# A change to a kernel

A Trainium2 kernel in raw Bass. Each change is traced through the code before it is run; then its result is given, and at the end why.

## The inputs

The reference program's inputs, by name, type and shape:

~~~text
x: float32 [12500, 128]
src: int32 [200000]
dst: int32 [200000]
edge_attr_64: float32 [200000, 64]
edge_weight1: float32 [200000, 1]
L0_gnn_u: float32 [8, 32]
L0_gnn_W1a: float32 [192, 128]
L0_gnn_b1a: float32 [128]
L0_gnn_W1b: float32 [128, 128]
L0_gnn_b1b: float32 [128]
L0_gnn_W2a: float32 [256, 128]
L0_gnn_b2a: float32 [128]
L0_gnn_W2b: float32 [128, 128]
L0_gnn_b2b: float32 [128]
L1_gnn_lin0_w: float32 [128, 128]
L1_gnn_lin0_b: float32 [128]
L1_gnn_lin1_w: float32 [128, 128]
L1_gnn_lin1_b: float32 [128]
L1_gnn_conv_w: float32 [3, 128, 128]
L1_gnn_conv_b: float32 [3, 128]
L1_gnn_bn_gamma: float32 [3, 128]
L1_gnn_bn_beta: float32 [3, 128]
L1_gnn_bn_mean: float32 [3, 128]
L1_gnn_bn_var: float32 [3, 128]
~~~

## The kernel

This version passes the check below. Parts that the changes do not touch are left out, as marked.

~~~python
from contextlib import ExitStack
import numpy as np
import concourse.bass as bass
from concourse import mybir
ALU = mybir.AluOpType
ACT = mybir.ActivationFunctionType
AXX = mybir.AxisListType.X
F32 = mybir.dt.float32
I32 = mybir.dt.int32
I16 = mybir.dt.int16
P = 128
FEATURES = 128
EDGE_FEATURES = 64
TILES = 8
EDGES = TILES * P
HALF = TILES // 2
CHUNK = 512
QUARTERS = CHUNK // P
LEAD = P - EDGE_FEATURES
WINDOW = LEAD + P
STEP = P
TABLES = 4
EPS = 1e-5
LAYERS = 3
GROUPS = [range(q, min(q + 3, TILES)) for q in range(0, TILES, 3)]
ZEROS = 1536
EARLY = 4
RING = 4
def sizes(nodes, edges):
# ... lines 30 to 37 stand in the diff
    ROWW = FEATURES + 1
    TROWS = NP + P
    p_table = nc.dram_tensor("p_table", [NP, FEATURES], F32, kind="Internal").ap()
    g_tables = [nc.dram_tensor(f"g_table{k}", [NP, FEATURES], F32, kind="Internal").ap() for k in range(2)]
    assert NP < 1 << 15
    index16 = nc.dram_tensor("index16", [SUPERS, 2, EDGES], I16, kind="Internal").ap()
    x1_rows = nc.dram_tensor("x1_rows", [NP, FEATURES], F32, kind="Internal").ap()
    dinv_row = nc.dram_tensor("dinv_row", [1, NP], F32, kind="Internal").ap()
    sums = [nc.dram_tensor(f"sums{k}", [TROWS, ROWW], F32, kind="Internal").ap() for k in range(TABLES)]
    whole = ExitStack()
    with whole:
        def sb(name, shape, dt=F32):
            return whole.enter_context(nc.sbuf_tensor(name, shape, dt))
        sem = lambda name: whole.enter_context(nc.semaphore(name))
        carrier = sem("carrier")
        acc = sb("acc", [P, NP])
        dinv = sb("dinv", [P, NP])
# ... lines 55 to 57 left out
        iota_w = sb("iota_w", [P, WINDOW])
# ... lines 59 to 74 left out
        lin1b_r = sb("lin1b_r", [P, FEATURES])
        cols = sb("cols", [P, 2 + 5 * LAYERS])
        bn_s = sb("bn_s", [P, LAYERS])
        bn_b = sb("bn_b", [P, LAYERS])
        bn_t = sb("bn_t", [P, LAYERS])
        bn_d = sb("bn_d", [P, LAYERS])
        first_i = sb("first_i", [1, SUPERS], I32)
# ... lines 82 to 98 stand in the diff
    squares = [(t["w1b"], ins["W1b"]),
               (t["w2x"], ins["W2a"][0:FEATURES, :]), (t["w2g"], ins["W2a"][FEATURES:, :]),
               (t["w2b"], ins["W2b"]), (t["lin0"], ins["lin0_w"]), (t["lin1"], ins["lin1_w"])]
    REST = 16 * (len(squares) + len(rows) + 3)
    SUPERS = index16.shape[0]
    rounds = [(n, min(P, SUPERS - n)) for n in range(0, SUPERS, P)]
    flat = TROWS * (FEATURES + 1) // P
    pieces = [(table, at, min(ZEROS, flat - at)) for table in sums for at in range(0, flat, ZEROS)]
    with ExitStack() as ctx:
        def sb(name, shape, dt=F32):
            return ctx.enter_context(nc.sbuf_tensor(name, shape, dt))
        xc, pr = sb("xc", [P, 2, CHUNK]), sb("pr", [P, 2, QUARTERS, FEATURES])
        whole_index, short_index = sb("whole_index", [P, 2, EDGES], I32), sb("short_index", [P, 2, EDGES], I16)
# ... lines 112 to 119 stand in the diff
        x_in = [sem(f"x_in{b}") for b in range(2)]
        stored = [sem(f"p_stored{b}") for b in range(2)]
        index_in, shortened, index_stored = sem("whole_index_in"), sem("shortened"), sem("index_stored")
        dst_in, steps, reduced = sem("dst_all_in"), sem("wide_steps"), sem("wide_reduced")
        zeroed, cleared = sem("zeroed"), sem("cleared")
        made, multiplied, biased = sem("made"), sem("multiplied"), sem("biased")
        bn, turned, copied, joined = sem("bn"), sem("w_turned"), sem("w_copied"), sem("w_joined")
        turned_w = sb("turned_w", [P, 2, FEATURES])
        ps_w = ctx.enter_context(nc.psum_tensor("ps_w", [P, 2, FEATURES], F32))
        block = ctx.enter_context(nc.Block())
        @block.sync
        def _(sp):
            sp.dma_start(w1x[:, :], ins["W1a"][0:FEATURES, :]).then_inc(weights_in, 16)
            sp.dma_start(b1a_r[:, :], ins["b1a"].rearrange("(a n) -> a n", a=1).to_broadcast([P, FEATURES])).then_inc(weights_in, 16)
            for b in range(2):
                sp.sem_inc(stored[b], 16)
            with sp.Fori(0, NCHUNK // 2) as i:
                for b in range(2):
                    c = i * 2 + b
                    sp.wait_ge(multiplied, c + 1)
                    sp.dma_start(xc[:, b, :], ins["xT"][:, bass.ds(c * CHUNK, CHUNK)]).then_inc(x_in[b], 16)
        @block.gpsimd
        def _(pool):
            nc.gpsimd.memset(ident[:, :], 0.0).then_inc(made, 1)
            nc.gpsimd.memset(triangle[:, :], 1.0).then_inc(made, 1)
            nc.gpsimd.memset(ones[:, :], 1.0)
            nc.gpsimd.memset(t["eps"][:, :], EPS)
            pool.wait_ge(made, 2)
            nc.gpsimd.affine_select(out=ident[:, :], in_=ident[:, :], compare_op=ALU.not_equal, fill=1.0, base=0,
                                    pattern=[[-1, P]], channel_multiplier=1).then_inc(made, 1)
            nc.gpsimd.affine_select(out=triangle[:, :], in_=triangle[:, :], compare_op=ALU.is_ge, fill=0.0, base=0,
                                    pattern=[[-1, P]], channel_multiplier=1).then_inc(made, 1)
            nc.gpsimd.iota(t["iota_w"][:, :], pattern=[[1, WINDOW]], base=0, channel_multiplier=0,
                           allow_small_or_imprecise_dtypes=True).then_inc(made, 1)
            for j, offset in enumerate((-EDGE_FEATURES, LEAD, 0)):
                nc.gpsimd.iota(t["part_node"][:, j:j + 1], pattern=[[0, 1]], base=offset, channel_multiplier=1,
                               allow_small_or_imprecise_dtypes=True).then_inc(made, 1)
            nc.gpsimd.iota(t["starts"][:, :], pattern=[[STEP, NP // STEP]], base=0, channel_multiplier=0,
# ... lines 158 to 164 stand in the diff
                if j > EARLY:
                    pool.wait_ge(multiplied, 2 + (j - EARLY) * NCHUNK // (len(pieces) - EARLY))
                pool.dma_start(table.rearrange("(p a) c -> p (a c)", p=P)[:, at:at + width], dinv[:, 0:width]).then_inc(zeroed, 16)
            pool.wait_ge(steps, 6)
            nc.gpsimd.partition_all_reduce(most[:, :], beyond[:, :], P, bass.bass_isa.ReduceOp.max).then_inc(reduced, 1)
            pool.wait_ge(zeroed, 16 * len(pieces))
        @block.tensor
        def _(pe):
            pe.sem_inc(multiplied, 2)
            pe.wait_ge(weights_in, 32)
            with pe.Fori(0, NCHUNK // 2) as i:
                for b in range(2):
# ... lines 177 to 179 left out
                    for q in range(QUARTERS):
                        last = nc.tensor.matmul(ps[b][:, q, :], xc[:, b, q * P:(q + 1) * P], w1x[:, :], start=True, stop=True)
                    last.then_inc(multiplied, 1)
# ... lines 183 to 186 left out
            for j in range(2):
                last = nc.tensor.matmul(ps_w[:, j, :], turned_w[:, j, :], t["w2g"][:, :], start=True, stop=True)
            last.then_inc(joined, 1)
        @block.vector
        def _(dve):
            nc.vector.memset(dinv[:, 0:ZEROS], 0.0).then_inc(cleared, 1)
            dve.sem_inc(biased, 2)
            dve.wait_ge(dst_in, 32)
            nc.vector.tensor_tensor(place[:, :, :], dst_c[:, :, :], t["first"][:, :].unsqueeze(2).to_broadcast([P, SUPERS, TILES]),
                                    ALU.subtract).then_inc(steps, 1)
            dve.wait_ge(steps, 1)
            places = place[:, :, :].rearrange("p n t -> p (n t)")
            nc.vector.tensor_reduce(ends[:, 0:1], places, AXX, ALU.min).then_inc(steps, 1)
            nc.vector.tensor_reduce(ends[:, 1:2], places, AXX, ALU.max).then_inc(steps, 1)
            dve.wait_ge(steps, 3)
            nc.vector.tensor_scalar(ends[:, 2:3], ends[:, 0:1], -1.0, None, ALU.mult).then_inc(steps, 1)
# ... lines 203 to 214 stand in the diff
                    dve.wait_ge(index_stored, 16 * j)
                nc.vector.tensor_scalar(short_index[0:count, :, :], whole_index[0:count, :, :], 0.0, None, ALU.add).then_inc(shortened, 1)
            nc.vector.memset(dinv[:, ZEROS:], 0.0)
            conv_b, gamma, beta, mean, var = (t["cols"][:, 2 + LAYERS * j:2 + LAYERS * (j + 1)] for j in range(5))
            dve.wait_ge(bn, 1)
            nc.vector.reciprocal(t["bn_d"][:, :], t["bn_t"][:, :]).then_inc(bn, 1)
            dve.wait_ge(bn, 2)
            nc.vector.tensor_tensor(t["bn_s"][:, :], t["bn_d"][:, :], gamma, ALU.mult).then_inc(bn, 1)
            nc.vector.tensor_tensor(t["bn_t"][:, :], conv_b, mean, ALU.subtract).then_inc(bn, 1)
            dve.wait_ge(bn, 4)
            nc.vector.tensor_tensor(t["bn_d"][:, :], t["bn_t"][:, :], t["bn_s"][:, :], ALU.mult).then_inc(bn, 1)
            dve.wait_ge(bn, 5)
            nc.vector.tensor_tensor(t["bn_b"][:, :], t["bn_d"][:, :], beta, ALU.add)
            dve.wait_ge(weights_in, 32)
            with dve.Fori(0, NCHUNK // 2) as i:
                for b in range(2):
                    c = i * 2 + b
                    dve.wait_ge(multiplied, c + 3)
                    dve.wait_ge(stored[b], (i + 1) * 16)
                    nc.vector.tensor_tensor(pr[:, b, :, :], ps[b][:, :, :],
                                            b1a_r[:, :].unsqueeze(1).to_broadcast([P, QUARTERS, FEATURES]),
# ... lines 236 to 241 stand in the diff
            act.dma_start(t["first"][:, :], ins["first"].to_broadcast([P, SUPERS])).then_inc(dst_in, 16)
            act.dma_start(t["cols"][:, :], ins["cols"]).then_inc(rest_in, 16)
            for j, (n, count) in enumerate(rounds):
                if j > 0:
                    act.wait_ge(shortened, j)
                for part, name in enumerate(("src_flat", "dst_flat")):
                    act.dma_start(whole_index[0:count, part, :], ins[name].rearrange("a (n e) -> (a n) e", e=EDGES)[n:n + count, :]).then_inc(index_in, 16)
                act.wait_ge(shortened, j + 1)
                act.dma_start(index16[n:n + count, :, :], short_index[0:count, :, :]).then_inc(index_stored, 16)
            for tile, source in squares:
                act.dma_start(tile[:, :], source).then_inc(rest_in, 16)
            for tile, name in rows:
                act.dma_start(tile[:, :], ins[name].rearrange("(a n) -> a n", a=1).to_broadcast([P, FEATURES])).then_inc(rest_in, 16)
# ... lines 255 to 261 stand in the diff
                for b in range(2):
                    c = i * 2 + b
                    act.wait_ge(biased, c + 3)
                    act.dma_start(p_table[bass.ds(c * CHUNK, CHUNK), :].rearrange("(q p) n -> p q n", p=P),
                                  pr[:, b, :, :]).then_inc(stored[b], 16)
            act.wait_ge(turned, 1)
            nc.scalar.activation(turned_w[:, :, :], ps_w[:, :, :], ACT.Copy).then_inc(copied, 1)
# ... lines 269 to 271 left out
            for b in range(2):
                act.wait_ge(stored[b], 16 * (NCHUNK // 2 + 1))
            act.wait_ge(index_stored, 16 * len(rounds))
def each_way(eng, t, program):
    flag = eng.value_load(t["wide"][0:1, 0:1], min_val=0, max_val=1)
    with eng.If(flag):
        program(True)
    with eng.Else():
        program(False)
def visits(eng, wide, n, slot, windows, carrier):
    if not wide:
        yield n, slot, None
        return
    eng.sem_inc(carrier, 1)
    with eng.Fori(0, windows // 2) as v:
        for s in range(2):
            yield n * windows + v * 2 + s, s, v * 2 + s
def message_pass(nc, t, ins, p_table, index16, sums, SUPERS):
    dinv, ident, ones = t["dinv"], t["ident"], t["ones"]
    NP = dinv.shape[1]
    WINDOWS = NP // STEP
    carrier = t["carrier"]
    with ExitStack() as ctx:
        def sb(name, shape, dt=F32):
            return ctx.enter_context(nc.sbuf_tensor(name, shape, dt))
        index_b = sb("index_b", [P, 2, 2, EDGES], I16)
        src_c = sb("src_c", [P, 2, TILES], I32)
        mixed = sb("mixed", [P, 2, EDGES])
        mixed_w = sb("mixed_w", [P, 2, FEATURES])
        pick = sb("pick", [P, 2, EDGES])
# ... lines 302 to 307 left out
        same = sb("same", [P, 2, TILES, P])
        rank = sb("rank", [P, TILES])
        source = sb("source", [P, TILES])
        offset = sb("offset", [P, TILES])
        moved = sb("moved", [P, TILES])
        rows = sb("rows", [P, 2, TILES, FEATURES + 1])
        total = sb("total", [P, 2, TILES, FEATURES + 1])
        target = sb("target", [P, 2, TILES], I32)
        ps_rows = [ctx.enter_context(nc.psum_tensor(f"ps_rows{h}", [P, HALF, FEATURES], F32)) for h in range(2)]
        ps_total = [ctx.enter_context(nc.psum_tensor(f"ps_total{g}", [P, len(group), FEATURES + 1], F32)) for g, group in enumerate(GROUPS)]
        ps_degree = ctx.enter_context(nc.psum_tensor("ps_degree", [P, WINDOW], F32))
        sem = lambda name: ctx.enter_context(nc.semaphore(name))
# ... lines 320 to 325 left out
        same_ready, marked_ready, steps = sem("same_ready"), sem("marked_ready"), sem("steps")
# ... lines 327 to 329 left out
        added = [sem(f"added{k}") for k in range(TABLES)]
# ... lines 331 to 333 left out
        def _(sp):
            def program(wide):
                with sp.Fori(0, SUPERS // 2) as i:
                    for b in range(2):
                        n = i * 2 + b
                        sp.wait_ge(index_free, n + 1)
                        sp.dma_start(index_b[:, b, :, :], index16[bass.ds(n, 1), :, :].to_broadcast([P, 2, EDGES])).then_inc(index_in[b], 16)
                        sp.dma_start(src_c[:, b, :], ins["src_cols"][:, bass.ds(n * TILES, TILES)]).then_inc(index_in[b], 16)
                        sp.wait_ge(attr_free, n + 1)
                        sp.dma_start(mixed[0:EDGE_FEATURES, b, :], ins["attrT"][:, bass.ds(n * EDGES, EDGES)]).then_inc(attr_in[b], 16)
                        for m, s, w in visits(sp, wide, n, b, WINDOWS, carrier):
                            base = w * STEP if wide else sp.value_load(t["first_i"][0:1, bass.ds(n, 1)], min_val=0, max_val=NP - WINDOW)
                            sp.wait_ge(visited, m * 2 + 2)
                            if not wide:
                                sp.dma_start(mixed_w[lead, s, :], p_table[bass.ds(base, LEAD), :]).then_inc(window_in[s], 16)
                            sp.dma_start(window[:, s, :], p_table[bass.ds(base if wide else base + LEAD, P), :]).then_inc(window_in[s], 16)
# ... lines 350 to 353 left out
        def _(dve):
            def pick_out(wide, n, m, s, b, w):
                if wide:
                    nc.vector.tensor_scalar(nodes_w[:, s, 1:2], t["part_node"][:, 2:3], t["starts"][:, bass.ds(w, 1)], None, ALU.add).then_inc(nodes_ready, 1)
                else:
                    nc.vector.tensor_scalar(nodes_w[:, s, :], t["part_node"][:, 0:2], t["first"][:, bass.ds(n, 1)], None, ALU.add).then_inc(nodes_ready, 1)
                dve.wait_ge(nodes_ready, m + 1)
                dve.wait_ge(visited, m * 2 + 2)
                if not wide:
                    nc.vector.tensor_scalar(mixed[lead, s, :], index_b[lead, b, 1, :], nodes_w[lead, s, 0:1], 0.0, ALU.is_equal, ALU.add,
                                            accum_out=degree_c[lead, s, 0:1]).then_inc(picks_ready, 1)
                nc.vector.tensor_scalar(pick[:, s, :], index_b[:, b, 1, :], nodes_w[:, s, 1:2], 0.0, ALU.is_equal, ALU.add,
                                        accum_out=degree_c[:, s, 1:2]).then_inc(picks_ready, 1)
# ... lines 367 to 371 left out
            def compare_sources(n, b):
# ... lines 373 to 375 left out
                for q in range(TILES):
                    last = nc.vector.scalar_tensor_tensor(out=same[:, b, q, :], in0=index_b[:, b, 0, q * P:(q + 1) * P], scalar=source[:, q:q + 1],
# ... lines 378 to 391 left out
            def program(wide):
                with dve.Fori(0, SUPERS // 2) as i:
                    for b in range(2):
                        n = i * 2 + b
                        dve.wait_ge(index_in[b], (i + 1) * 32)
                        if not wide:
                            pick_out(wide, n, n, b, b, None)
                            spread_degrees(wide, n, b)
                        else:
                            dve.wait_ge(attr_free, n + 1)
                        compare_sources(n, b)
                        find_targets(n, b)
                        for m, s, w in visits(dve, wide, n, b, WINDOWS, carrier):
                            if wide:
                                pick_out(wide, n, m, s, b, w)
                                spread_degrees(wide, m, s)
                                add_degrees(wide, m, w * STEP)
                        dve.wait_ge(target_ready, n + 1)
                        dve.sem_inc(index_free, 1)
                        if not wide:
                            add_degrees(wide, n, dve.value_load(t["first_i"][0:1, bass.ds(n, 1)], min_val=0, max_val=NP - WINDOW))
# ... lines 413 to 416 left out
        def _(pe):
            def edges_of(h, q):
                return slice((h * HALF + q) * P, (h * HALF + q + 1) * P)
            def from_both(h, b):
                for q in range(HALF):
                    e = edges_of(h, q)
                    nc.tensor.matmul(ps_rows[h][:, q, :], mixed[:, b, e], mixed_w[:, b, :], start=True, stop=False)
                    last = nc.tensor.matmul(ps_rows[h][:, q, :], pick[:, b, e], window[:, b, :], start=False, stop=True)
# ... lines 425 to 429 left out
            def from_window(h, s):
                for q in range(HALF):
                    last = nc.tensor.matmul(ps_rows[h][:, q, :], pick[:, s, edges_of(h, q)], window[:, s, :],
# ... lines 433 to 440 left out
            def program(wide):
                with pe.Fori(0, SUPERS // 2) as i:
                    for b in range(2):
                        n = i * 2 + b
                        pe.wait_ge(attr_in[b], (i + 1) * 16)
                        if wide:
                            for h in range(2):
                                pe.wait_ge(rows_ready, n * 2 + h + 1)
                                from_attributes(h, b)
                        for m, s, w in visits(pe, wide, n, b, WINDOWS, carrier):
                            pe.wait_ge(window_in[s], (n * (WINDOWS // 2) + (w - s) // 2) * 16 + 16 if wide else i * 32 + 32)
                            pe.wait_ge(picks_ready, m + 1 if wide else m * 2 + 2)
                            for h in range(2):
                                if wide:
                                    from_window(h, s)
                                else:
                                    pe.wait_ge(rows_ready, n * 2 + h + 1)
                                    from_both(h, b)
                                if h == 0:
                                    sum_degrees(wide, m, s)
                        pe.wait_ge(same_ready, n + 1)
                        for g, group in enumerate(GROUPS):
                            pe.wait_ge(rows_ready, n * 2 + group[-1] // HALF + 3)
                            pe.wait_ge(total_ready, n * len(GROUPS) + g + 1)
                            for q in group:
                                last = nc.tensor.matmul(ps_total[g][:, q - group[0], :], same[:, b, q, :], rows[:, b, q, :], start=True, stop=True)
                            last.then_inc(total_done, 1)
                        pe.wait_ge(total_done, (n + 1) * len(GROUPS))
                        pe.sem_inc(attr_free, 1)
# ... lines 470 to 475 left out
        def _(act):
            def program(wide):
                with act.Fori(0, SUPERS // 2) as i:
                    for b in range(2):
                        n = i * 2 + b
                        for h in range(2):
                            last = (n + 1) * WINDOWS - 1 if wide else n
                            act.wait_ge(visited, last * 2 + CREDIT + h + 1)
                            nc.scalar.activation(rows[:, b, h * HALF:(h + 1) * HALF, 0:FEATURES], ps_rows[h][:, :, :], ACT.Relu).then_inc(rows_ready, 1)
                        act.wait_ge(total_free, n + 1)
                        for g, group in enumerate(GROUPS):
                            act.wait_ge(total_done, n * len(GROUPS) + g + 1)
                            nc.scalar.activation(total[:, b, group[0]:group[-1] + 1, :], ps_total[g][:, :, :], ACT.Copy).then_inc(total_ready, 1)
# ... lines 489 to 512 left out
def degree_roots(nc, degree, row):
    with ExitStack() as ctx:
        spread = ctx.enter_context(nc.sbuf_tensor("spread", [P, degree.shape[1] // P], F32))
# ... lines 516 to 550 left out
def update_nodes(nc, t, ins, sums, dinv_row, x1_rows, g_table, NCHUNK):
    ident, dinv, acc = t["ident"], t["dinv"], t["acc"]
    b2a, lin0_b = t["cols"][:, 0:1], t["cols"][:, 1:2]
    spread = [P, QUARTERS, FEATURES]
    carrier = t["carrier"]
    with ExitStack() as ctx:
        def sb(name, shape, dt=F32):
            return ctx.enter_context(nc.sbuf_tensor(name, shape, dt))
# ... lines 559 to 569 left out
        pa, pb, po, pt, pl, pc, pd = (ctx.enter_context(nc.psum_tensor(x, spread, F32)) for x in ("pa", "pb", "po", "pt", "pl", "pc", "pd"))
        flat = lambda ps: ps[:, :, :].rearrange("p q n -> p (q n)")
        sem = lambda name: ctx.enter_context(nc.semaphore(name))
# ... lines 573 to 663 left out
        def _(pe):
            def step(k, live):
                if live(1):
                    c, b, _ = live(1)
                    pe.wait_ge(diagonals, c * 2 + 2)
                    for q in range(QUARTERS):
                        last = nc.tensor.matmul(pa[:, q, :], total[:, b, q, 0:FEATURES], scale_d[:, b, q, :], start=True, stop=True)
# ... lines 671 to 688 left out
                if live(2):
# ... lines 690 to 692 left out
                    for q in range(QUARTERS):
                        last = nc.tensor.transpose(pt[:, q, :], x1[:, b, q, :], ident[:, :])
                    last.then_inc(turned, 1)
                if live(1):
# ... lines 697 to 699 left out
                    for q in range(QUARTERS):
                        last = nc.tensor.matmul(po[:, q, :], mid_c[:, q * P:(q + 1) * P], t["w2b"][:, :], start=True, stop=True)
                    last.then_inc(outed, 1)
            pipeline(pe, NCHUNK, 4, step)
        @block.scalar
        def _(act):
            def step(k, live):
# ... lines 707 to 730 left out
                if live(3):
                    c, b, used = live(3)
                    act.wait_ge(projected, c + 1)
                    nc.scalar.activation(acc[:, bass.ds(c * CHUNK, CHUNK)], flat(pd), ACT.Copy).then_inc(acc_ready, 1)
                    act.wait_ge(g_stored[b], used * 16 + 16)
                    nc.scalar.activation(g_rows[:, b, :, :], pc[:, :, :], ACT.Copy).then_inc(g_ready, 1)
                if live(2):
# ... lines 738 to 741 left out
                    act.dma_start(x1_rows[bass.ds(c * CHUNK, CHUNK), :].rearrange("(q p) n -> p q n", p=P),
                                  x1[:, b, :, :]).then_inc(x1_stored[b], 16)
                if live(3):
                    c, b, _ = live(3)
                    act.wait_ge(g_ready, c + 2)
                    act.dma_start(g_table[bass.ds(c * CHUNK, CHUNK), :].rearrange("(q p) n -> p q n", p=P),
# ... lines 748 to 754 left out
            pipeline(act, NCHUNK, 4, step)
            for b in range(2):
                act.wait_ge(x1_stored[b], NCHUNK // 2 * 16 + 16)
                act.wait_ge(g_stored[b], NCHUNK // 2 * 16 + 16)
# ... lines 759 to 767 left out
        nc.vector.bn_aggr(moments[:, q, :], stats[:, q, :]).then_inc(mom, 1)
    dve.wait_ge(mom, c * QUARTERS + QUARTERS)
def project_chunk(nc, weights, hs_c, ps_rows, ps_cols):
    for q in range(QUARTERS):
        nc.tensor.matmul(ps_rows[:, q, :], hs_c[:, q * P:(q + 1) * P], weights, start=True, stop=True)
    return nc.tensor.matmul(ps_cols, weights, hs_c, start=True, stop=True)
def convolve_semaphores(sem):
# ... lines 775 to 785 stand in the diff
            return ctx.enter_context(nc.sbuf_tensor(f"{name}{layer}", shape, dt))
        src_c, dst_c = sb("gsrc", [P, RING, TILES], I32), sb("gdst", [P, 2, TILES], I32)
        place = sb("place", [P, 2, TILES])
        pick = sb("gpick", [P, 2, TILES, WINDOW])
        rows = sb("grows", [P, RING, TILES, FEATURES])
        ps = [ctx.enter_context(nc.psum_tensor(f"gps{layer}_{b}", [P, WINDOW], F32)) for b in range(2)]
        src_in, dst_in, rows_in = sems["src_in"], sems["dst_in"], sems["rows_in"]
        dst_free, rows_used, placed, picked, added, summed, issued = (
            sems[x] for x in "dst_free rows_used placed picked acc_added summed gathers_issued".split())
        done = layer * SUPERS
        if layer + 1 < LAYERS:
            chunk_end = project_steps(nc, t, ctx, sb, g_next, layer, layer * NCHUNK, chunk_sems)
# ... lines 798 to 833 stand in the diff
                for r in range(RING):
                    n = i * RING + r + done
                    at = bass.ds((i * RING + r) * TILES, TILES)
                    sp.wait_ge(rows_used, n + 1)
                    sp.dma_start(src_c[:, r, :], ins["src_cols"][:, at]).then_inc(src_in[r], 16)
                    sp.wait_ge(dst_free, n + 1)
                    sp.dma_start(dst_c[:, r % 2, :], ins["dst_cols"][:, at]).then_inc(dst_in[r % 2], 16)
        @block.gpsimd
        def _(pool):
            with pool.Fori(0, SUPERS // RING) as i:
                for r in range(RING):
                    pool.wait_ge(src_in[r], (i + done // RING + 1) * 16)
                    pool.sem_inc(issued, 1)
                    for q in range(TILES):
                        pool.indirect_dma_start(rows[:, r, q, :], None, g_table,
                                                bass.IndirectOffsetOnAxis(ap=src_c[:, r, q:q + 1], axis=0)).then_inc(rows_in[r], 16)
        @block.vector
        def _(dve):
            def pick_out(local, m, s, b, w):
                dve.wait_ge(summed, m + 1)
                start, span = (t["first"][:, bass.ds(local, 1)], WINDOW) if w is None else (t["starts"][:, bass.ds(w, 1)], STEP)
                nc.vector.tensor_tensor(place[:, s, :], dst_c[:, b, :], start.to_broadcast([P, TILES]), ALU.subtract).then_inc(placed, 1)
                dve.wait_ge(placed, m + 1)
                for q in range(TILES):
                    last = nc.vector.tensor_scalar(pick[:, s, q, 0:span], t["iota_w"][:, 0:span], place[:, s, q:q + 1], None, ALU.is_equal)
                last.then_inc(picked, 1)
            def add_sums(m, s, base, span):
# ... lines 861 to 909 stand in the diff
            with act.Fori(0, NCHUNK) as c:
                chunk_end["scalar"](act, c)
            chunk_end["stores"](act)
def project_semaphores(sem):
    return {x: sem(x + "_p") for x in "scaled h_ready hs_ready projected g_ready acc_ready g_stored".split()}
def project_steps(nc, t, ctx, sb, g_table, layer, done, sems):
    acc, dinv = t["acc"], t["dinv"]
    spread = [P, QUARTERS, FEATURES]
    t_c, h_c, hs_c, g_rows = sb("t_c", [P, CHUNK]), sb("h_c", [P, CHUNK]), sb("hs_c", [P, CHUNK]), sb("g_rows", spread)
    pr = ctx.enter_context(nc.psum_tensor(f"pr{layer}", spread, F32))
    pc = ctx.enter_context(nc.psum_tensor(f"pc{layer}", [P, CHUNK], F32))
    scaled, h_ready, hs_ready, projected, g_ready, acc_ready, g_stored = (
        sems[x] for x in "scaled h_ready hs_ready projected g_ready acc_ready g_stored".split())
    def vector(dve, c):
        at, n = bass.ds(c * CHUNK, CHUNK), c + done
        nc.vector.tensor_tensor(t_c[:, :], acc[:, at], dinv[:, at], ALU.mult).then_inc(scaled, 1)
        dve.wait_ge(h_ready, n + 1)
        nc.vector.tensor_tensor(hs_c[:, :], h_c[:, :], dinv[:, at], ALU.mult).then_inc(hs_ready, 1)
        dve.wait_ge(projected, n + 1)
        nc.vector.tensor_scalar(acc[:, at], pc[:, :], 0.0, None, ALU.add).then_inc(acc_ready, 1)
    def tensor(pe, c):
        n = c + done
# ... lines 932 to 934 left out
        project_chunk(nc, t["conv"][:, layer + 1, :], hs_c[:, :], pr, pc[:, :]).then_inc(projected, 1)
    def scalar(act, c):
        n = c + done
        act.wait_ge(scaled, n + 1)
        nc.scalar.activation(h_c[:, :], t_c[:, :], ACT.Relu, bias=t["bn_b"][:, layer:layer + 1],
                             scale=t["bn_s"][:, layer:layer + 1]).then_inc(h_ready, 1)
# ... lines 941 to 944 left out
        act.dma_start(g_table[bass.ds(c * CHUNK, CHUNK), :].rearrange("(q p) n -> p q n", p=P), g_rows[:, :, :]).then_inc(g_stored, 16)
    def start(act):
        if layer == 0:
# ... lines 948 to 950 left out
    def stores(act):
        act.wait_ge(g_stored, (done + acc.shape[1] // CHUNK + 1) * 16)
    return {"vector": vector, "tensor": tensor, "scalar": scalar, "stores": stores, "start": start}
def finish_steps(nc, t, ctx, sb, x1_rows, out):
    acc, dinv = t["acc"], t["dinv"]
    spread = [P, QUARTERS, FEATURES]
    layer = LAYERS - 1
    t_c, h_c = sb("t_c", [P, CHUNK]), sb("h_c", [P, CHUNK])
    x1, x1_bias, res, y = sb("x1", spread), sb("x1_bias", spread), sb("res", spread), sb("y", spread)
    stats, moments, dev, inv, shift = norm_tiles(sb)
    ps = ctx.enter_context(nc.psum_tensor("ps_f", spread, F32))
    x1_in, stored, scaled, h_ready, biased, lined, res_ready, stat, stat_seen, mom, dev_ready, inv_ready, shift_ready, y_ready = (
        ctx.enter_context(nc.semaphore(f"{x}_f")) for x in
        "x1_in stored scaled h_ready biased lined res_ready stat stat_seen mom dev_ready inv_ready shift_ready y_ready".split())
    def vector(dve, c):
        at = bass.ds(c * CHUNK, CHUNK)
        nc.vector.tensor_tensor(t_c[:, :], acc[:, at], dinv[:, at], ALU.mult).then_inc(scaled, 1)
        dve.wait_ge(x1_in, c * 16 + 16)
        nc.vector.tensor_tensor(x1_bias[:, :, :], x1[:, :, :], t["lin1b_r"][:, :].unsqueeze(1).to_broadcast(spread), ALU.add).then_inc(biased, 1)
# ... lines 970 to 972 left out
        nc.vector.tensor_tensor(res[:, :, :], ps[:, :, :], x1_bias[:, :, :], ALU.add).then_inc(res_ready, 1)
# ... lines 974 to 978 left out
        nc.vector.scalar_tensor_tensor(out=shift[:, :], in0=moments[:, :, 0], scalar=-1.0, in1=inv[:, :],
                                       op0=ALU.mult, op1=ALU.mult).then_inc(shift_ready, 1)
        dve.wait_ge(shift_ready, c + 1)
        dve.sem_inc(stat_seen, 1)
    def tensor(pe, c):
        pe.wait_ge(h_ready, c + 1)
        for q in range(QUARTERS):
            last = nc.tensor.matmul(ps[:, q, :], h_c[:, q * P:(q + 1) * P], t["lin1"][:, :], start=True, stop=True)
        last.then_inc(lined, 1)
    def scalar(act, c):
        act.dma_start(x1[:, :, :], x1_rows[bass.ds(c * CHUNK, CHUNK), :].rearrange("(q p) n -> p q n", p=P)).then_inc(x1_in, 16)
        act.wait_ge(scaled, c + 1)
        nc.scalar.activation(h_c[:, :], t_c[:, :], ACT.Relu, bias=t["bn_b"][:, layer:layer + 1],
                             scale=t["bn_s"][:, layer:layer + 1]).then_inc(h_ready, 1)
# ... lines 993 to 1008 left out
def kernel(**inputs):
# ... lines 1010 to 1012 left out
    nodes, edges = a["x"].shape[0], a["src"].shape[0]
    NP, SUPERS = sizes(nodes, edges)
    EP = SUPERS * EDGES
    def padded(v, rows, fill=0):
# ... lines 1017 to 1030 left out
    ins = {k[3:]: nc.dram_tensor(k, v.shape, mybir.dt.from_np(v.dtype), kind="ExternalInput").ap() for k, v in arrays.items()}
# ... lines 1032 to 1035 left out
~~~

## The check

Each version is built for the chip and then run in the instruction-level simulator with its race detector on. The run must end, and the outputs must be finite and agree with the reference within bounds. A version can fail by a data race, a semaphore race, a deadlock, NaN or inf, wrong values, a read of memory that it has not written, or a refusal by the build. The simulator fills memory that was never written with NaN and refuses most reads of bytes that still belong to an earlier tile.

## Change 1, to the kernel above

~~~diff
--- before.py
+++ after.py
@@ -30,8 +30,6 @@
     chunks = -(-(nodes + 1 + WINDOW) // CHUNK)
     supers = -(-edges // EDGES)
     return (chunks + chunks % 2) * CHUNK, supers + -supers % RING
-def supers_of_chunk(nodes, edges):
-    return -(-CHUNK * edges // (nodes * EDGES * RING)) * RING
 def build(nc, nodes, edges, ins, out):
     NP, SUPERS = sizes(nodes, edges)
     NCHUNK = NP // CHUNK
@@ -82,17 +80,18 @@
         first = sb("first", [P, SUPERS], I32)
         starts = sb("starts", [P, NP // STEP])
         wide = sb("wide", [P, 1], I32)
-        uneven = sb("uneven", [P, 1], I32)
-        PACE = supers_of_chunk(nodes, edges)
-        setup(nc, locals(), ins, p_table, index16, sums, NP, NCHUNK, TROWS, PACE)
+        ends_at = sb("ends_at", [P, SUPERS // 2], I32)
+        chunk_at = sb("chunk_at", [P, SUPERS // 2], I32)
+        late = sb("late", [P, NCHUNK], I32)
+        setup(nc, locals(), ins, p_table, index16, sums, NP, NCHUNK, TROWS)
         message_pass(nc, locals(), ins, p_table, index16, sums, SUPERS)
         degree_roots(nc, dinv, dinv_row)
         update_nodes(nc, locals(), ins, sums, dinv_row, x1_rows, g_tables[0], NCHUNK)
         convolve_sems, project_sems = convolve_semaphores(sem), project_semaphores(sem)
         for layer in range(LAYERS):
-            convolve(nc, locals(), ins, g_tables[layer % 2], g_tables[(layer + 1) % 2], x1_rows, out, SUPERS, NCHUNK, PACE, layer,
+            convolve(nc, locals(), ins, g_tables[layer % 2], g_tables[(layer + 1) % 2], x1_rows, out, SUPERS, NCHUNK, layer,
                      convolve_sems, project_sems)
-def setup(nc, t, ins, p_table, index16, sums, NP, NCHUNK, TROWS, PACE):
+def setup(nc, t, ins, p_table, index16, sums, NP, NCHUNK, TROWS):
     dinv, ident, ones, triangle = t["dinv"], t["ident"], t["ones"], t["triangle"]
     w1x, b1a_r = t["w1x"], t["b1a_r"]
     rows = [(t["b1b_r"], "b1b"), (t["b2b_r"], "b2b"), (t["lin1b_r"], "lin1_b")]
@@ -112,8 +111,12 @@
         dst_c, place = sb("dst_all", [P, SUPERS, TILES], I32), sb("place_all", [P, SUPERS, TILES])
         ends = sb("ends", [P, 4])
         beyond, most = sb("beyond", [P, 1]), sb("most", [P, 1])
-        paced = sb("paced", [P, -(-SUPERS // PACE), PACE])
-        behind, lag = sb("behind", [P, SUPERS]), sb("lag", [P, 1])
+        PAIRS = SUPERS // 2
+        chunk_no, chunk_end = sb("chunk_no", [P, NCHUNK]), sb("chunk_end", [P, NCHUNK])
+        passed = sb("passed", [P, PAIRS - 1, NCHUNK])
+        full = sb("full", [P, PAIRS + 1])
+        more, drop = sb("more", [P, PAIRS]), sb("drop", [P, SUPERS - 1])
+        worst, good, early = sb("worst", [P, 2]), sb("good", [P, 2]), sb("early", [P, 1])
         ps = [ctx.enter_context(nc.psum_tensor(f"ps{b}", [P, QUARTERS, FEATURES], F32)) for b in range(2)]
         sem = lambda name: ctx.enter_context(nc.semaphore(name))
         weights_in, rest_in = sem("weights_in"), sem("rest_in")
@@ -158,7 +161,9 @@
                            allow_small_or_imprecise_dtypes=True).then_inc(made, 1)
             nc.gpsimd.iota(t["spare"][:, :], pattern=[[0, 1]], base=NP, channel_multiplier=1,
                            allow_small_or_imprecise_dtypes=True).then_inc(made, 1)
-            nc.gpsimd.iota(paced[:, :, :], pattern=[[CHUNK, -(-SUPERS // PACE)], [0, PACE]], base=-CHUNK, channel_multiplier=0,
+            nc.gpsimd.iota(chunk_no[:, :], pattern=[[1, NCHUNK]], base=0, channel_multiplier=0,
+                           allow_small_or_imprecise_dtypes=True).then_inc(made, 1)
+            nc.gpsimd.iota(chunk_end[:, :], pattern=[[CHUNK, NCHUNK]], base=CHUNK, channel_multiplier=0,
                            allow_small_or_imprecise_dtypes=True).then_inc(made, 1)
             pool.wait_ge(cleared, 1)
             for j, (table, at, width) in enumerate(pieces):
@@ -203,12 +208,22 @@
             nc.vector.tensor_scalar(ends[:, 3:4], ends[:, 1:2], float(WINDOW - 1), None, ALU.subtract).then_inc(steps, 1)
             dve.wait_ge(steps, 5)
             nc.vector.tensor_tensor(beyond[:, :], ends[:, 2:3], ends[:, 3:4], ALU.max).then_inc(steps, 1)
-            dve.wait_ge(made, 11)
-            nc.vector.tensor_tensor(behind[:, :], paced[:, :, :].rearrange("p a b -> p (a b)")[:, 0:SUPERS], t["first"][:, :], ALU.subtract).then_inc(steps, 1)
-            dve.wait_ge(steps, 7)
-            nc.vector.tensor_reduce(lag[:, :], behind[:, :], AXX, ALU.max).then_inc(steps, 1)
+            dve.wait_ge(made, 12)
+            pair_first = t["first"][:, :].rearrange("p (n two) -> p n two", two=2)[:, 1:, 0]
+            nc.vector.tensor_tensor(passed[:, :, :], pair_first.unsqueeze(2).to_broadcast([P, PAIRS - 1, NCHUNK]),
+                                    chunk_end[:, :].unsqueeze(1).to_broadcast([P, PAIRS - 1, NCHUNK]), ALU.is_ge).then_inc(steps, 1)
+            nc.vector.memset(full[:, 0:1], 0.0)
+            nc.vector.tensor_tensor(drop[:, :], t["first"][:, 0:SUPERS - 1], t["first"][:, 1:], ALU.subtract).then_inc(steps, 1)
             dve.wait_ge(steps, 8)
-            nc.vector.tensor_scalar(t["uneven"][:, :], lag[:, :], 0.0, None, ALU.is_gt)
+            nc.vector.tensor_reduce(full[:, 1:PAIRS], passed[:, :, :], AXX, ALU.add).then_inc(steps, 1)
+            nc.vector.tensor_reduce(worst[:, 0:1], drop[:, :], AXX, ALU.max).then_inc(steps, 1)
+            dve.wait_ge(steps, 10)
+            nc.vector.tensor_scalar(full[:, PAIRS:], full[:, PAIRS - 1:PAIRS], 0.0, None, ALU.add).then_inc(steps, 1)
+            dve.wait_ge(steps, 11)
+            nc.vector.tensor_tensor(more[:, :], full[:, 1:], full[:, 0:PAIRS], ALU.subtract).then_inc(steps, 1)
+            nc.vector.tensor_scalar(t["chunk_at"][:, :], full[:, 0:PAIRS], 0.0, None, ALU.add)
+            dve.wait_ge(steps, 12)
+            nc.vector.tensor_reduce(worst[:, 1:2], more[:, :], AXX, ALU.max).then_inc(steps, 1)
             for j, (_, count) in enumerate(rounds):
                 dve.wait_ge(index_in, 32 * j + 32)
                 if j > 0:
@@ -236,6 +251,19 @@
                                             ALU.add).then_inc(biased, 1)
             dve.wait_ge(reduced, 1)
             nc.vector.tensor_scalar(t["wide"][:, :], most[:, :], 0.0, None, ALU.is_gt)
+            dve.wait_ge(steps, 13)
+            nc.vector.tensor_scalar(good[:, 0:1], most[:, :], 0.0, None, ALU.is_le).then_inc(steps, 1)
+            nc.vector.tensor_scalar(good[:, 1:2], worst[:, 1:2], 1.0, None, ALU.is_le).then_inc(steps, 1)
+            dve.wait_ge(steps, 15)
+            nc.vector.scalar_tensor_tensor(out=early[:, :], in0=worst[:, 0:1], scalar=0.0, in1=good[:, 0:1],
+                                           op0=ALU.is_le, op1=ALU.mult).then_inc(steps, 1)
+            dve.wait_ge(steps, 16)
+            nc.vector.tensor_tensor(early[:, :], early[:, :], good[:, 1:2], ALU.mult).then_inc(steps, 1)
+            dve.wait_ge(steps, 17)
+            nc.vector.tensor_scalar(t["ends_at"][:, :], more[:, :], early[:, 0:1], None, ALU.mult)
+            nc.vector.tensor_tensor(worst[:, 0:1], full[:, PAIRS:], early[:, :], ALU.mult).then_inc(steps, 1)
+            dve.wait_ge(steps, 18)
+            nc.vector.tensor_scalar(t["late"][:, :], chunk_no[:, :], worst[:, 0:1], None, ALU.is_ge)
         @block.scalar
         def _(act):
             act.dma_start(dst_c[:, :, :].rearrange("p n t -> p (n t)"), ins["dst_cols"]).then_inc(dst_in, 16)
@@ -255,7 +283,7 @@
             act.dma_start(t["conv"][:, :, :], ins["conv_w"].rearrange("l k n -> k l n")).then_inc(rest_in, 16)
             act.dma_start(t["first_i"][:, :], ins["first"]).then_inc(rest_in, 16)
             act.wait_ge(rest_in, REST)
-            act.wait_ge(made, 10)
+            act.wait_ge(made, 12)
             nc.scalar.activation(t["bn_t"][:, :], t["cols"][:, 2 + 4 * LAYERS:2 + 5 * LAYERS], ACT.Sqrt,
                                  bias=t["eps"][:, 0:1]).then_inc(bn, 1)
             with act.Fori(0, NCHUNK // 2) as i:
@@ -775,11 +803,10 @@
     one = "dst_free rows_used placed picked acc_added summed gathers_issued"
     return {**{x: sem(x) for x in one.split()}, "src_in": [sem(f"src_in{r}") for r in range(RING)],
             "dst_in": [sem(f"dst_in{b}") for b in range(2)], "rows_in": [sem(f"rows_in{r}") for r in range(RING)]}
-def convolve(nc, t, ins, g_table, g_next, x1_rows, out, SUPERS, NCHUNK, PACE, layer, sems, chunk_sems):
+def convolve(nc, t, ins, g_table, g_next, x1_rows, out, SUPERS, NCHUNK, layer, sems, chunk_sems):
     acc = t["acc"]
     NP = acc.shape[1]
     WINDOWS = NP // STEP
-    WHOLE = SUPERS // PACE
     carrier = t["carrier"]
     with ExitStack() as ctx:
         def sb(name, shape, dt=F32):
@@ -798,36 +825,17 @@
         else:
             chunk_end = finish_steps(nc, t, ctx, sb, x1_rows, out)
         block = ctx.enter_context(nc.Block())
-        def in_turn(eng, way, ring, end):
-            if way == "even":
-                for j in range(PACE // RING):
-                    ring(j)
-                with eng.Fori(0, WHOLE - 1) as c:
-                    for j in range(PACE // RING):
-                        ring((c + 1) * (PACE // RING) + j)
+        def in_turn(eng, wide, super_tile, end):
+            with eng.Fori(0, SUPERS // RING) as i:
+                for r in range(RING):
+                    super_tile(i, r)
+                    if r % 2 == 1 and not wide:
+                        pair = i * (RING // 2) + r // 2
+                        with eng.If(eng.value_load(t["ends_at"][0:1, bass.ds(pair, 1)], min_val=0, max_val=1)):
+                            end(eng.value_load(t["chunk_at"][0:1, bass.ds(pair, 1)], min_val=0, max_val=NCHUNK - 1))
+            with eng.Fori(0, NCHUNK) as c:
+                with eng.If(eng.value_load(t["late"][0:1, bass.ds(c, 1)], min_val=0, max_val=1)):
                     end(c)
-                for i in range(WHOLE * PACE // RING, SUPERS // RING):
-                    ring(i)
-                with eng.Fori(WHOLE - 1, NCHUNK) as c:
-                    end(c)
-            else:
-                with eng.Fori(0, SUPERS // RING) as i:
-                    ring(i)
-                with eng.Fori(0, NCHUNK) as c:
-                    end(c)
-        def each_of_three(eng, program):
-            flag = eng.value_load(t["wide"][0:1, 0:1], min_val=0, max_val=1)
-            with eng.If(flag):
-                program("wide")
-            with eng.Else():
-                if WHOLE < 2:
-                    program("narrow")
-                else:
-                    flag = eng.value_load(t["uneven"][0:1, 0:1], min_val=0, max_val=1)
-                    with eng.If(flag):
-                        program("narrow")
-                    with eng.Else():
-                        program("even")
         @block.sync
         def _(sp):
             with sp.Fori(0, SUPERS // RING) as i:
@@ -861,49 +869,47 @@
                 dve.wait_ge(summed, m + 3)
                 dve.wait_ge(added, m + 2)
                 nc.vector.tensor_tensor(acc[:, bass.ds(base, span)], acc[:, bass.ds(base, span)], ps[s][:, 0:span], ALU.add).then_inc(added, 1)
-            def program(way):
-                wide = way == "wide"
-                def ring(i):
-                    for r in range(RING):
-                        local, b = i * RING + r, r % 2
-                        n = local + done
-                        dve.wait_ge(dst_in[b], (i * (RING // 2) + done // 2 + r // 2 + 1) * 16)
-                        for m, s, w in visits(dve, wide, n, b, WINDOWS, carrier):
-                            pick_out(local, m, s, b, w)
-                            if wide:
-                                add_sums(m, s, w * STEP, STEP)
-                        dve.sem_inc(dst_free, 1)
-                        if not wide:
-                            add_sums(n, b, dve.value_load(t["first_i"][0:1, bass.ds(local, 1)], min_val=0, max_val=NP - WINDOW), WINDOW)
-                in_turn(dve, way, ring, lambda c: chunk_end["vector"](dve, c))
+            def program(wide):
+                def super_tile(i, r):
+                    local, b = i * RING + r, r % 2
+                    n = local + done
+                    dve.wait_ge(dst_in[b], (i * (RING // 2) + done // 2 + r // 2 + 1) * 16)
+                    for m, s, w in visits(dve, wide, n, b, WINDOWS, carrier):
+                        pick_out(local, m, s, b, w)
+                        if wide:
+                            add_sums(m, s, w * STEP, STEP)
+                    dve.sem_inc(dst_free, 1)
+                    if not wide:
+                        add_sums(n, b, dve.value_load(t["first_i"][0:1, bass.ds(local, 1)], min_val=0, max_val=NP - WINDOW), WINDOW)
+                    if wide or r % 2 == 1:
+                        dve.wait_ge(added, (n + 1) * WINDOWS + 2 if wide else n + 3)
+                        dve.sem_inc(carrier, 1)
+                in_turn(dve, wide, super_tile, lambda c: chunk_end["vector"](dve, c))
             if layer == 0:
                 dve.sem_inc(dst_free, 2)
-            each_of_three(dve, program)
+            each_way(dve, t, program)
         @block.tensor
         def _(pe):
-            def program(way):
-                wide = way == "wide"
+            def program(wide):
                 span = STEP if wide else WINDOW
-                def ring(i):
-                    for r in range(RING):
-                        local, b = i * RING + r, r % 2
-                        n = local + done
-                        pe.wait_ge(rows_in[r], (i + done // RING + 1) * 16 * TILES)
-                        for m, s, w in visits(pe, wide, n, b, WINDOWS, carrier):
-                            pe.wait_ge(picked, m + 1)
-                            pe.wait_ge(added, m + 1)
-                            for q in range(TILES):
-                                last = nc.tensor.matmul(ps[s][:, 0:span], rows[:, r, q, :], pick[:, s, q, 0:span], start=(q == 0), stop=(q == TILES - 1))
-                            last.then_inc(summed, 1)
-                        last_visit = (n + 1) * WINDOWS - 1 if wide else n
-                        pe.wait_ge(summed, last_visit + 3)
-                        pe.sem_inc(rows_used, 1)
-                in_turn(pe, way, ring, lambda c: chunk_end["tensor"](pe, c))
+                def super_tile(i, r):
+                    n, b = i * RING + r + done, r % 2
+                    pe.wait_ge(rows_in[r], (i + done // RING + 1) * 16 * TILES)
+                    for m, s, w in visits(pe, wide, n, b, WINDOWS, carrier):
+                        pe.wait_ge(picked, m + 1)
+                        pe.wait_ge(added, m + 1)
+                        for q in range(TILES):
+                            last = nc.tensor.matmul(ps[s][:, 0:span], rows[:, r, q, :], pick[:, s, q, 0:span], start=(q == 0), stop=(q == TILES - 1))
+                        last.then_inc(summed, 1)
+                    last_visit = (n + 1) * WINDOWS - 1 if wide else n
+                    pe.wait_ge(summed, last_visit + 3)
+                    pe.sem_inc(rows_used, 1)
+                in_turn(pe, wide, super_tile, lambda c: chunk_end["tensor"](pe, c))
             if layer == 0:
                 pe.sem_inc(summed, 2)
                 pe.sem_inc(rows_used, RING)
                 pe.sem_inc(added, 2)
-            each_of_three(pe, program)
+            each_way(pe, t, program)
         @block.scalar
         def _(act):
             chunk_end["start"](act)
~~~

### Trace

1. Hunks in order.
- `supers_of_chunk` goes, and with it `PACE`.
- `build` replaces `uneven` by `ends_at` and `chunk_at` (both [P, SUPERS // 2] I32) and `late` ([P, NCHUNK] I32).
- `setup` replaces `paced`, `behind`, `lag` by `chunk_no`, `chunk_end`, `passed`, `full`, `more`, `drop`, `worst`, `good`, `early`.
- Pool's one `paced` iota becomes two, on `made`.
- DVE in `setup` gets new ops on `steps`, before the index rounds and again after `reduced`.
- ACT waits for `made` 12 instead of 10.
- `convolve` drops `WHOLE`. `in_turn` now branches on `ends_at` after each odd super-tile, then on `late` per chunk. DVE gains a wait on `added` with a `carrier` increment, and PE's program is restructured.

2. `made`. Two memsets give 2, two affine_selects 4, `iota_w` 5, three `part_node` iotas 8, `starts` 9, `spare` 10, `chunk_no` 11, `chunk_end` 12. DVE's `dve.wait_ge(made, 12)` therefore covers both new iotas. Pool issues all of these before `pool.wait_ge(cleared, 1)`, and `cleared` comes from DVE's first memset. ACT's wait for 12 is reachable without any conv loop progress. No cycle.

3. `steps`, counted. `place` 1, two reductions 2 and 3, `ends` columns 4 and 5, `beyond` 6. Then `passed` 7, `drop` 8. The wait for 8 precedes `full[:, 1:PAIRS]` (9) and `worst[:, 0:1]` (10). The wait for 10 precedes the copy to `full[:, PAIRS:]` (11). The wait for 11 precedes `more` (12). The wait for 12 precedes `worst[:, 1:2]` (13). After the loop: wait 13, `good` 14 and 15, wait 15, `early` 16, wait 16, `early` in place 17, wait 17, `worst[:, 0:1]` 18, wait 18, `late`. Every value read that has an increment on `steps` is behind the wait for that increment. Pool's wait for 6 still needs `beyond`, because all increments of `steps` come from DVE, whose queue is strict FIFO.

4. Is the memset of `full[:, 0:1]`, which has no increment, ordered before `more`? It lies in front of `drop` on the same engine, and `drop`'s increment to 8 is waited for. The page on VectorE says a semaphore, or even one intervening op, removed a stale read in its measurement; here there are several ops and waits. Closed by `dve.wait_ge(steps, 8)`. The unsignalled writes to `chunk_at`, `ends_at` and `late` are read only in `convolve`'s blocks, several blocks later.

5. Shapes. SUPERS is a multiple of RING = 4, so PAIRS is at least 2. `pair_first` is the view [P, PAIRS, 2] cut to [:, 1:, 0], giving [P, PAIRS - 1] with step 2, broadcast to NCHUNK. `chunk_end` is broadcast over pairs. The output `passed` is fp32 [P, PAIRS - 1, NCHUNK], and its X reduction gives [P, PAIRS - 1] for `full[:, 1:PAIRS]`. `more` has PAIRS columns from `full[:, 1:]` and `full[:, 0:PAIRS]`. `drop` has SUPERS - 1 columns on all three sides. All operands are in SBUF, and pointer scalars are [P, 1] fp32. Reductions write fp32, so no low-precision add arises. Int32 inputs are converted and exact below 2^24, while NP is below 32768.

6. Meaning, by hand. Let SUPERS = 8, NCHUNK = 4, first = 0, 100, 300, 450, 600, 800, 1100, 1300. Pair starts after pair 0 are 300, 600, 1100, so `full` = 0, 0, 1, 2, 2. Then `more` = 0, 1, 1, 0 and `chunk_at` = 0, 0, 1, 2. After pair 1 chunk 0 ends; the next base is 600, beyond 512. After pair 2 chunk 1 ends; the next base is 1100, beyond 1024. `late` = 0, 0, 1, 1, so chunks 2 and 3 follow. Each chunk ends exactly once and in ascending order, which the `n + 1` waits and ACT's plain `Fori(0, NCHUNK)` need.

7. Can a later window touch an ended chunk? `early` needs `worst[:, 0:1] <= 0`, so `first` never drops, and it needs `most <= 0`, so every destination lies inside its window. Later bases are at or above the chunk's end. If `first` does drop, `early` = 0: then `ends_at` is 0 (a negative `more` times 0 is still zero) and `late` is 1 for all chunks. A pair that passes two chunks gives `more` = 2 and also turns `early` off. The same holds for wide input, where `in_turn` skips the `ends_at` branch. Correct in each mode.

8. Bounds of `chunk_at`. Bases are at most NP - WINDOW, so the last chunk's end, NP, is never passed. The count is at most NCHUNK - 1, matching `max_val=NCHUNK - 1`. `pair = i * 2 + r // 2` reaches SUPERS // 2 - 1 at the last trip.

9. `acc` on DVE. Narrow add for tile n waits `added` >= n + 2 and raises it to n + 3, counting PE's initial 2. Does `chunk_end["vector"]` read `acc` before the last add has landed? First pair: r = 1, n = 1, wait `added` >= 4, which is 2 plus two adds. In layer 1, first pair with SUPERS = 8: n = 9, wait 12 = 2 + 10. Last wide tile: `(n + 1) * WINDOWS + 2` is all visits plus 2. The following `sem_inc(carrier, 1)` carries the wait ahead of the branch. Adds on even tiles are followed by tile r + 1's own wait. Closed.

10. The chunk end writes `acc[:, at]` from `pc` without a wait afterwards. The next `add_sums` covers [base, base + 192) with base at or past the chunk's end: disjoint bytes. The next chunk end reads another 512 columns. The following layer is behind the block's end.

11. Deadlock across engines. PE at pair end has passed `summed` >= n + 3, so DVE can add. DVE then does `scaled`, ACT gives `h_ready`, DVE gives `hs_ready`, PE projects, DVE takes `projected`. PE and DVE load the same flags and run the ends at the same points, and ACT follows by counts only. PE does not need DVE's next `picked` before the end. Pool and SP depend only on `rows_used`, `dst_free` and `src_in`, which precede the end. In the last layer `x1_in` comes from ACT's per-chunk load, and `lined` after `h_ready`; the same order fits. PE's waits inside `tensor` of `project_steps` are left out, but they are reached in the same chunk order.

12. DRAM and PSUM. `g_next` is never the table the current gathers read. `pr`, `pc`, `ps` are unchanged allocations. PE projects between accumulation groups, after each group's last matmul, so no open group is cleared.

13. Space. The whole-kernel growth is 4 * SUPERS + 4 * NCHUNK bytes per partition. `passed` takes 4 * (PAIRS - 1) * NCHUNK in `setup` only. `each_way`, `If` and `value_load` are already used on these engines, though an `If` inside `Fori` adds live registers, and their limit is not shown.

14. Weighing. No printed line gives a race, a hang or a wrong chunk. The riskiest new access is the chunk end's read and rewrite of `acc` amid the adds. Its read is closed by `dve.wait_ge(added, ... n + 3)`, its bytes by the `drop` and `pair_first` tests. What remains is space for `passed` and registers for the nested branches. The forecast is that the version should pass.

Verdict before the run: it passes the check (chance of passing: 82 in 100).

### Result

The version passed the check.

## Why change 1 passed

A near version failed with a data race:

~~~text
RaceCondition: Single-core race (core 0)
READ(acc) without proper synchronization with prior op WRITE(acc) which is DVE instruction #4455, but this READ is only synchronized with DVE instructions through #4454.
Prior Instruction I-3440 : DVE TensorTensor out=[dt.float32@acc_set:R[DVE_tmp_3443][[13312, 128], [1, 192]]] in=[dt.float32@acc_set:R[DVE_tmp_3443][[13312, 128], [1, 192]], dt.float32@gps0_1_set:[[192, 128], [1, 192]]] op=AluOpType.add  update:S[acc_added]++1
[cut]
~~~

From that version to this one:

~~~diff
--- before.py
+++ after.py
@@ -882,4 +882,7 @@
                     if not wide:
                         add_sums(n, b, dve.value_load(t["first_i"][0:1, bass.ds(local, 1)], min_val=0, max_val=NP - WINDOW), WINDOW)
+                    if wide or r % 2 == 1:
+                        dve.wait_ge(added, (n + 1) * WINDOWS + 2 if wide else n + 3)
+                        dve.sem_inc(carrier, 1)
                 in_turn(dve, wide, super_tile, lambda c: chunk_end["vector"](dve, c))
             if layer == 0:
~~~

The chunk end now runs directly after an odd super-tile. Its first op reads `acc[:, at]`, and the last `add_sums` may have just written part of those columns: with bases 450 then 600, the window 450 to 641 overlaps chunk 0. Two DVE ops in sequence do not order a read after a write. The VectorE skill page says the DRAIN does not make this safe; a semaphore or one intervening DVE op removed the stale read in its measurement, and the wait used here is the semaphore.

`add_sums` waits for the previous add only. Its own increment takes `added` to n + 3 in narrow mode. The new `dve.wait_ge(added, (n + 1) * WINDOWS + 2 if wide else n + 3)` waits for exactly that before `in_turn` can branch to `end`.

The near version lacks this wait and the following `dve.sem_inc(carrier, 1)`. Its message names the `add` from `gps0_1` (layer 0, odd slot), instruction #4455, with the reader synchronized only through #4454, one short. The reader is cut; likely it is the `t_c` multiply in `chunk_end["vector"]`. No run separates the wait from the carrier increment.

The old kernel had no such wait. Likely its distance protected it: its chunk ends came after a further `PACE` super-tiles on the even way and after all super-tiles on the others, so the newest add usually lay outside the chunk read next.

The trace in hindsight. The forecast was right. Step 9 decided it: narrow tile n raises `added` to n + 3, and in the example n = 9 waits for 12 = 2 + 10, which is the protection the near run shows to be needed. One small count is off: step 13 leaves out the 4 bytes per partition that the removed `uneven` gives back, which changes nothing in the verdict. Step 11 passed over left-out PE waits, and step 13 left space and registers open; the pass settles both for the build and simulator only. It also bears out step 11's finding of no deadlock for the tested inputs. The message gives `acc` 13312 columns, so 26 chunks. The 192-column add in the message shows that the near run took the narrow program; whether its chunk ends ran under `ends_at` or under `late` is not printed. No chip run is shown.

To carry over. When a consumer is moved directly behind an accumulating write on the same VectorE queue, check that a wait covers that write's own increment, not only the previous one's; the skill page says queue order and the DRAIN do not make the read safe.
